# A change to a kernel

A Trainium2 kernel in raw Bass. Each change is traced through the code before it is run; then its result is given, and at the end why.

## The inputs

From the reference program:

~~~python
kernel_name = 'mk_decoder_preln_d1_seqx_r8_9c7a1d'
~~~

The reference program's inputs, by name, type and shape:

~~~text
x: float32 [4, 512, 128]
ctx_768: float32 [4, 32, 96]
L0_attn_W_q: float32 [128, 128]
L0_attn_W_dkv: float32 [128, 32]
L0_attn_W_uk: float32 [32, 128]
L0_attn_W_uv: float32 [32, 128]
L0_attn_W_o: float32 [128, 128]
L0_attn_ln_gamma: float32 [32]
L0_attn_ln_beta: float32 [32]
L0_xattn_Wq: float32 [128, 512]
L0_xattn_Wk: float32 [96, 512]
L0_xattn_Wv: float32 [96, 512]
L0_xattn_Wo: float32 [512, 128]
L0_xattn_bo: float32 [128]
L0_ffn_w_gate: float32 [352, 128]
L0_ffn_w_up: float32 [352, 128]
L0_ffn_w_down: float32 [128, 352]
~~~

## The kernel

This version passes the check below. Parts that the changes do not touch are left out, as marked.

~~~python
import concourse.bass as bass
from concourse import mybir
from contextlib import ExitStack
B, S, DM = 4, 512, 128
P = 128
NT = S // P
H, HD = 16, 8
LAT = 32
NG, GH = 4, 4
XH, XD, XK, CW = 8, 64, 32, 96
XI = XH * XD
FF = 352
BLK = 16
FFB = FF // BLK
WALL = 3 * P + 3 * P + FF
R = 4
RX = R + 1
G2 = 2
EPS = 1e-5
SCALE = float(HD) ** -0.5
XSCALE = float(XD) ** -0.5
ROUND = 1.5 * 2.0 ** 22
BIT_DOWN = 1.0 - 2.0 ** -24
NEG = -1.0e30
SPLIT = 6 * HD
Q_PARTS = [(0, 3), (0, 2), (0, 1)]
K_PARTS = [(0, 0, 0), (1, 1), (2,)]
OFF = [0, 512, 1024, 896]
def decoder_layer(nc, x, ctx_768, L0_attn_W_q, L0_attn_W_dkv, L0_attn_W_uk, L0_attn_W_uv, L0_attn_W_o,
# ... lines 30 to 32 left out
    ALU, ACT, AX = mybir.AluOpType, mybir.ActivationFunctionType, mybir.AxisListType
    parts_dram = nc.dram_tensor("parts_dram", (2, 6, H * HD, S), bf16).ap()
    ctx = ExitStack()
    with ctx:
        def sb(name, shape, dt=f32):
            return ctx.enter_context(nc.sbuf_tensor(name, shape, dt))
        def pb(name, cols=512, dt=f32):
            return ctx.enter_context(nc.psum_tensor(name, [P, cols], dt))
# ... lines 41 to 55 left out
        def early(shape):
            return carve("early", shape)
        def late(shape):
            return carve("late", shape)
        def sem(name):
            return ctx.enter_context(nc.semaphore(name))
        wq_in = sb("wq_in", [P, DM])
        wuk_in = sb("wuk_in", [P, DM])
        wq = sb("wq", [P, DM])
        wqr = sb("wqr", [P, DM])
        wdkv = sb("wdkv", [P, LAT])
        wuk = sb("wuk", [P, DM])
        wukr = sb("wukr", [P, DM])
# ... lines 69 to 71 left out
        beta = sb("beta", [LAT, 1])
        bo = sb("bo", [P, DM])
        cos = sb("cos", [P, S])
        sin = sb("sin", [P, S])
# ... lines 76 to 102 left out
        xn = sb("xn", [P, NT, DM])
        xnT = sb("xnT", [P, S])
        lat = sb("lat", [P, NT, LAT])
# ... lines 106 to 109 left out
        latn = sb("latn", [P, NT, LAT])
        latT = sb("latT", [P, S])
        turned = sb("turned", [P, 2, 2, S])
# ... lines 113 to 117 left out
        nmax = sb("nmax", [P, NT, GH])
# ... lines 119 to 156 left out
        reciph = sb("reciph", [P, R, FFB])
        dqhT = late([P, R, 3 * P])
        outr = sb("outr", [P, NT, DM])
        stp = [pb(f"stp{i}") for i in range(3)]
        mxp = [pb(f"mxp{i}") for i in range(2)]
        pvp = pb("pvp")
        misc = [pb(f"misc{i}") for i in range(2)]
        banks = misc + stp + mxp
        def bank_of(k, side):
            return side if k < LAST else 2 + k % NT
        names = """consts_ready zeros_ready attn_w_loaded ffn_w_loaded xattn_w_loaded
# ... lines 168 to 180 left out
        def wait(eng, name, value):
            if not isinstance(value, int):
                eng.wait_ge(s[name], value)
                eng.nop(nofuse=True)
            elif value > 0:
                eng.wait_ge(s[name], value)
# ... lines 187 to 191 left out
        def in_range(k):
            return 0 <= k < NSLOT
# ... lines 194 to 265 left out
        def _(pool):
# ... lines 267 to 281 left out
            def rstd_of(mv, var, rstd, name, sl, n):
                wait(pool, "mv" + name, n + 1)
                g.tensor_scalar(var[:, sl], mv[:, sl, 1], EPS, None, ALU.add).then_inc(s["var" + name], 1)
                wait(pool, "var" + name, n + 1)
                g.tensor_tensor(rstd[:, sl], var[:, sl], halfneg[:, sl], ALU.pow).then_inc(s["rstd" + name], 1)
            def rope_sum(b, side):
                n = 2 * b + side
                wait(pool, "turned_d", 2 * n + 2)
                g.tensor_tensor(roped[:, side, :], turned[:, side, 0, :], turned[:, side, 1, :], ALU.add)\
                    .then_inc(s["roped_d"], 1)
            def part_rest(b, side):
                n = 2 * b + side
                wait(pool, "high_d", n + 1)
                g.tensor_tensor(rest[:, side, :], roped[:, side, :], parts[:, side, 0, :], ALU.subtract)\
                    .then_inc(s["rest_d"], 1)
            def part_low(b, side):
                n = 2 * b + side
                wait(pool, "mid_d", n + 1)
                g.tensor_tensor(parts[:, side, 2, :], rest[:, side, :], parts[:, side, 1, :], ALU.subtract)\
                    .then_inc(s["low_d"], 1)
# ... lines 302 to 315 left out
            def stage_b(k, u):
                r = k % R
                if u == 4:
                    wait(pool, "xrden_d", k + 1)
                    wait(pool, "xprobT_mm", k - R + 1)
                    g.tensor_tensor(xprob[:, r, :].rearrange("p (h k) -> p h k", k=XK), xexp[:, r, :, :],
                                    spread(xrden[:, r, :], XK), ALU.mult).then_inc(s["xprob_d"], 1)
                if u == 7:
                    rstd_of(mv3, var3, rstd3, "3_d", slice(r, r + 1), k)
                if u == 9:
                    wait(pool, "recipx_d", k + 1)
                    wait(pool, "dqx_d", k - R + 1)
                    g.tensor_tensor(blocks(normx[:, r, :]), blocks(xn3[:, r, :]), spread(recipx[:, r, :], BLK),
                                    ALU.mult).then_inc(s["normx_d"], 1)
            def finish_fp4(norm, expo, scale, dst, sum_name, round_name, dq_name, n):
                wait(pool, sum_name, n + 1)
                g.tensor_tensor(norm, norm, expo, ALU.subtract).then_inc(s[round_name], 1)
                wait(pool, round_name, n + 1)
                g.tensor_tensor(blocks(dst), blocks(norm), spread(scale, BLK), ALU.mult).then_inc(s[dq_name], 1)
            def stage_c(k, u):
# ... lines 336 to 340 left out
                if u == 5:
                    wait(pool, "reciph_d", k + 1)
                    g.tensor_tensor(blocks(tanh[:, r, :]), blocks(hid[:, r, :]), spread(reciph[:, r, :], BLK),
                                    ALU.mult).then_inc(s["normh_d"], 1)
                if u == 7:
                    finish_fp4(tanh[:, r, :], gated[:, r, :], scaleh[:, r, :], hid[:, r, :], "sumh_d", "roundh_d",
                               "dqh_d", k)
            def project(b, g_, u):
                if (g_, u) == (0, 0):
                    rstd_of(mv1, var1, rstd1, "1_d", slice(0, NT), b)
                if (g_, u) == (0, 8):
                    rstd_of(mvl, varl, rstdl, "l_d", slice(0, NT), b)
                if (g_, u) == (1, 5):
                    rope_sum(b, 0)
                if (g_, u) == (1, 7):
                    part_rest(b, 0)
                if (g_, u) == (1, 8):
                    rope_sum(b, 1)
                if (g_, u) == (1, 9):
                    part_low(b, 0)
                if (g_, u) == (2, 0):
                    part_rest(b, 1)
                if (g_, u) == (2, 2):
                    part_low(b, 1)
            def set_up(n, u):
                if (n, u) == (0, 6):
                    pool.wait_ge(s["w_recip"], 1)
                    g.tensor_tensor(blocks(wnorm[:, :]), blocks(wraw[:, :]), spread(wrecip[:, :], BLK), ALU.mult)\
                        .then_inc(s["w_norm"], 1)
                if (n, u) == (1, 2):
                    finish_fp4(wnorm[:, :], wexp[:, :], wscale[:, :], wraw[:, :], "w_sum", "w_round", "w_dq", 0)
            for k in ((0, 0), (0, 8), (1, 5), (1, 7)):
                project(0, *k)
            pool.wait_ge(s["rest_d"], 1)
            g.memset(ks[32:SPLIT + 2, :, :], 1.0).then_inc(s["consts_ready"], 1)
            pool.wait_ge(s["consts_ready"], 3)
            g.memset(va[:, :, :, :], 0.0).then_inc(s["consts_ready"], 1)
            pool.wait_ge(s["consts_ready"], 4)
            g.memset(va[:, :, :, HD:HD + 1], 1.0).then_inc(s["consts_ready"], 1)
            for k in ((1, 9), (1, 8), (2, 0), (2, 2)):
                project(0, *k)
            g.memset(kx[:, :, :, :], 0.0)
            g.memset(vx[:, :, :, :], 0.0).then_inc(s["consts_ready"], 1)
            for n in range(NSLOT + 5):
# ... lines 385 to 399 left out
        def _(act):
            def copy(dst, src, scale=1.0):
                return nc.scalar.activation(dst, src, ACT.Copy, scale=scale)
# ... lines 403 to 411 left out
            def high_part(b, side):
                n = 2 * b + side
                wait(act, "roped_d", n + 1)
                wait(act, "parts_stored" + str(side), 48 * b)
                copy(parts[:, side, 0, :], roped[:, side, :]).then_inc(s["high_d"], 1)
            def mid_part(b, side):
                n = 2 * b + side
                wait(act, "rest_d", n + 1)
                copy(parts[:, side, 1, :], rest[:, side, :]).then_inc(s["mid_d"], 1)
            def project(b, g, u):
                if (g, u) == (0, 4):
                    act.wait_ge(s["xnT_mm"], b + 1)
                    copy(xnT[:, :], misc[1][:, :]).then_inc(s["xnT_d"], 1)
                if (g, u) == (0, 6):
                    act.wait_ge(s["lat_mm"], b + 1)
                    wait(act, "latn_d", b)
                    copy(lat[:, :, :], misc[0][:, 0:NT * LAT].rearrange("p (t l) -> p t l", l=LAT))\
                        .then_inc(s["lat_d"], 1)
                if (g, u) == (1, 1):
                    act.wait_ge(s["latT_mm"], b + 1)
                    wait(act, "v_mm", b)
                    nc.scalar.activation(latT[0:LAT, :], misc[1][0:LAT, :], ACT.Identity, bias=beta[:, :],
                                         scale=gamma[:, :]).then_inc(s["latT_d"], 1)
                if (g, u) == (1, 6):
                    high_part(b, 0)
                if (g, u) == (1, 8):
                    mid_part(b, 0)
                if (g, u) == (1, 9):
                    high_part(b, 1)
                if (g, u) == (2, 1):
                    mid_part(b, 1)
            def values_in(b):
                act.wait_ge(s["v_mm"], b + 1)
                wait(act, "pv_mm", NG * b)
                copy(va[:, :, :, 0:HD], misc[0][:, :].rearrange("p (t h d) -> p t h d", t=NT, d=HD))\
                    .then_inc(s["va_d"], 1)
            def set_up(step):
                m = misc[0]
                act.wait_ge(s["set_mm"], step + 1)
                if step == 0:
                    copy(contextT[:, :], m[0:CW, 0:P]).then_inc(s["set_evac"], 1)
                elif step in (1, 2):
                    src = m[:, :].rearrange("p (c k) -> p c k", c=XI // P)
                    dst = (kx, vx)[step - 1]
                    copy(dst[0:XD, 0, :, :], src[0:XD])
                    copy(dst[XD:P, 1, :, :], src[XD:P]).then_inc(s["set_evac"], 1)
                elif step == 3:
                    copy(xwqT[:, :, :], m[:, :].rearrange("p (c k) -> p c k", c=XI // P)).then_inc(s["set_evac"], 1)
                elif step in (4, 5):
                    for i in range(4):
                        last = copy(wqk[:, :, 4 * (step - 4) + i, :],
                                    m[:, i * P:(i + 1) * P].rearrange("p (b k) -> p b k", k=XK), XSCALE)
                    last.then_inc(s["set_evac"], 1)
                elif step in (6, 7):
                    copy(vwo[:, step - 6, :, :], m[:, :].rearrange("p (b n) -> p b n", b=B)).then_inc(s["set_evac"], 1)
                elif step in (8, 9):
                    copy(wguT[:, step - 8, :], m[:, 0:FF]).then_inc(s["set_evac"], 1)
                else:
                    copy(wdT[:, 0:2, :], m[:, 0:2 * P].rearrange("p (c n) -> p c n", c=2))
                    copy(wdT[0:FF - 2 * P, 2, :], m[0:FF - 2 * P, 2 * P:3 * P]).then_inc(s["set_evac"], 1)
            def exp_unit(n, u):
                act.wait_ge(s["st_mm"], 10 * n + u + 1)
                if u == 0:
                    wait(act, "pv_mm", n - 1)
                pair, k = u // 5, u % 5
                bank = stp[(10 * n + u) % 3]
                if k < 4:
                    at = 512 * (k % 2)
                    dst, src = probs[n % 2][:, 2 * pair + k // 2, at:at + 512], bank[:, :]
                else:
                    dst = probs[n % 2][:, 2 * pair:2 * pair + 2, 1024:1280]
                    src = bank[:, :].rearrange("p (h q) -> p h q", h=2)
                nc.scalar.activation(dst, src, ACT.Exp, scale=SCALE).then_inc(s["probs_d"], 1)
            def max_rows(n):
                act.wait_ge(s["nrows_mm"], n + 1)
                wait(act, "nrows_placed", 16 * n)
                copy(nrows[:, :], misc[1][0:2 * GH, 0:S // 2].bitcast(bf16)).then_inc(s["nrows_d"], 1)
            def values_out(n):
                act.wait_ge(s["pv_mm"], n + 1)
                wait(act, "oTT_mm", n - 1)
                copy(oT[:, n % G2, :], pvp[:, :]).then_inc(s["oT_d"], 1)
# ... lines 493 to 502 left out
            def stage_b(k, u):
                r = k % R
                if u == 2:
                    act.wait_ge(s["xsh_d"], k + 1)
                    wait(act, "xprob_d", k - R + 1)
                    nc.scalar.activation(xexp[:, r, :, :], xsh[:, r, :, :], ACT.Exp).then_inc(s["xexp_d"], 1)
                if u == 5:
                    act.wait_ge(s["xprobT_mm"], k + 1)
                    wait(act, "xo_mm", k - R + 1)
                    copy(xprobT[:, r, :], banks[bank_of(k, 0)][:, 0:2 * P]).then_inc(s["xprobT_d"], 1)
# ... lines 513 to 528 left out
                        .then_inc(s["dqhT_d"], 1)
            act.wait_ge(s["attn_w_loaded"], 16 * 9)
            act.wait_ge(s["consts_ready"], 2)
            for k in ((0, 4), (0, 6), (1, 1), (1, 6), (1, 8)):
                project(0, *k)
            act.wait_ge(s["consts_ready"], 5)
            values_in(0)
            project(0, 1, 9)
            project(0, 2, 1)
            max_rows(0)
            for n in range(NSLOT + 5):
                b, g = n // NG, n % NG
                for u in range(10):
# ... lines 542 to 546 left out
                        stage_b(k, u)
                    if b < B - 1:
                        project(b + 1, g, u)
                    if 0 < b < B and (g, u) == (0, 9):
                        values_in(b)
                    if (n, u) in SET_UP:
                        if SET_UP.index((n, u)) == 1:
                            act.wait_ge(s["consts_ready"], 6)
                        set_up(SET_UP.index((n, u)))
                    if u == 8 and in_range(n + 1):
                        max_rows(n + 1)
                    if u == 8 and in_range(n - 1):
                        values_out(n - 1)
# ... lines 560 to 562 left out
        def _(dve):
            v = nc.vector
            def row_stats(src, stats, mv, name, tiles, n, places=None):
                for t, at in zip(tiles, places or tiles):
                    last = v.bn_stats(stats[:, t, :], src[:, at, :])
                last.then_inc(s["stats" + name], 1)
                wait(dve, "stats" + name, n + 1)
                for t in tiles:
                    last = v.bn_aggr(mv[:, t, :], stats[:, t, :])
                last.then_inc(s["mv" + name], 1)
            def norm_rows(src, dst, mv, rstd, name, tiles, n, done, places=None):
                wait(dve, "rstd" + name, n + 1)
                for t, at in zip(tiles, places or tiles):
                    last = v.tensor_scalar(dst[:, t, :], src[:, at, :], mv[:, t, 0:1], rstd[:, t:t + 1],
                                           ALU.subtract, ALU.mult)
                last.then_inc(s[done], 1)
            def block_scale(src, scale, recip, max_name, scale_name, recip_name, n):
                v.tensor_reduce(scale, blocks(src), axis=AX.X, op=ALU.max, apply_absolute_value=True)\
                    .then_inc(s[max_name], 1)
                wait(dve, max_name, n + 1)
                v.tensor_scalar(scale, scale, 1.0 / 6.0, 1e-12, ALU.mult, ALU.max).then_inc(s[scale_name], 1)
                wait(dve, scale_name, n + 1)
                v.reciprocal(recip, scale).then_inc(s[recip_name], 1)
            def round_fp4(norm, expo, norm_name, exp_name, clamp_name, sum_name, n):
# ... lines 587 to 589 left out
                wait(dve, exp_name, n + 1)
                v.tensor_scalar(expo, expo, 1.0, ROUND, ALU.max, ALU.mult).then_inc(s[clamp_name], 1)
                wait(dve, clamp_name, n + 1)
                v.scalar_tensor_tensor(norm, norm, BIT_DOWN, expo, ALU.mult, ALU.add).then_inc(s[sum_name], 1)
            def turn(b, side, k):
                n = 4 * b + 2 * side + k
                dve.wait_ge(s["rope_mm"], n + 1)
                wait(dve, "low_d", 2 * b + side - 1)
                v.tensor_tensor(turned[:, side, k, :], misc[k][:, :], (cos, sin)[k][:, :], ALU.mult)\
                    .then_inc(s["turned_d"], 1)
            def project(b, g, u):
                if (g, u) == (0, 0):
                    dve.wait_ge(x_loaded[b], 16)
                    row_stats(xin[:, b], stats1, mv1, "1_d", range(NT), b)
                if (g, u) == (0, 2):
                    wait(dve, "xnT_mm", b)
                    norm_rows(xin[:, b], xn, mv1, rstd1, "1_d", range(NT), b, "xn_d")
                if (g, u) == (0, 8):
                    dve.wait_ge(s["lat_d"], b + 1)
                    row_stats(lat, statsl, mvl, "l_d", range(NT), b)
                if (g, u) == (1, 0):
                    wait(dve, "latT_mm", b)
                    norm_rows(lat, latn, mvl, rstdl, "l_d", range(NT), b, "latn_d")
                if g == 1 and u in (3, 4, 6, 7):
                    i = (3, 4, 6, 7).index(u)
                    turn(b, i // 2, i % 2)
            def turned_weights():
                for dst, turn_, src in ((wq, wqr, wq_in), (wuk, wukr, wuk_in)):
                    w = src[:, :].rearrange("p (h d) -> p d h", d=HD)
                    d = turn_[:, :].rearrange("p (d h) -> p d h", d=HD)
                    v.tensor_copy(dst[:, :].rearrange("p (d h) -> p d h", d=HD), w)
                    v.tensor_scalar(d[:, 0:HD // 2, :], w[:, HD // 2:HD, :], -1.0, None, ALU.mult)
                    last = v.tensor_copy(d[:, HD // 2:HD, :], w[:, 0:HD // 2, :])
                last.then_inc(s["w_turned"], 1)
            def set_up(n, u):
                if (n, u) == (0, 5):
                    dve.wait_ge(s["ffn_w_loaded"], 16 * 5)
                    block_scale(wraw[:, :], wscale[:, :], wrecip[:, :], "w_max", "w_scale", "w_recip", 0)
                if (n, u) == (0, 9):
                    round_fp4(wnorm[:, :], wexp[:, :], "w_norm", "w_exp", "w_clamp", "w_sum", 0)
            def max_unit(n, m):
                dve.wait_ge(s["mx_mm"], 12 * n + m + 1)
                if m == 0:
                    wait(dve, "nlow_d", n)
                i, h, k = MAX_UNITS[m]
                w = P * (i + 1)
                v.tensor_reduce(nmax[:, i, h:h + k], mxp[m % 2][:, 0:k * w].rearrange("p (h w) -> p h w", h=k),
                                axis=AX.X, op=ALU.max, negate=True).then_inc(s["nmax_d"], 1)
            def max_parts(n):
                dve.wait_ge(s["nmax_d"], 12 * (n + 1))
                wait(dve, "nrows_mm", n)
                v.tensor_copy(nparts[:, :, 0, :], nmax[:, :, :]).then_inc(s["nhigh_d"], 1)
                dve.wait_ge(s["nhigh_d"], n + 1)
                v.tensor_tensor(nparts[:, :, 1, :], nmax[:, :, :], nparts[:, :, 0, :], ALU.subtract)\
                    .then_inc(s["nlow_d"], 1)
# ... lines 645 to 667 left out
            def stage_b(k, u):
                r = k % R
                if u == 1:
                    dve.wait_ge(s["sim_mm"], k + 1)
                    sim = banks[bank_of(k, 0)][:, 0:XH * XK].rearrange("p (h k) -> p h k", k=XK)
                    v.tensor_reduce(xmax[:, r, :], sim, axis=AX.X, op=ALU.max).then_inc(s["xmax_d"], 1)
                    dve.wait_ge(s["xmax_d"], k + 1)
                    wait(dve, "xexp_d", k - R + 1)
                    v.tensor_tensor(xsh[:, r, :, :], sim, spread(xmax[:, r, :], XK), ALU.subtract)\
                        .then_inc(s["xsh_d"], 1)
                if u == 3:
                    dve.wait_ge(s["xexp_d"], k + 1)
                    v.tensor_reduce(xden[:, r, :], xexp[:, r, :, :], axis=AX.X, op=ALU.add).then_inc(s["xden_d"], 1)
                    dve.wait_ge(s["xden_d"], k + 1)
                    wait(dve, "xprob_d", k - R + 1)
                    v.reciprocal(xrden[:, r, :], xden[:, r, :]).then_inc(s["xrden_d"], 1)
                if u == 7:
                    dve.wait_ge(s["xo_mm"], k + 1)
                    dve.wait_ge(s["x1b_d"], k + 1)
                    wait(dve, "outr_d", k - RX + 1)
                    v.tensor_tensor(x2[:, k % RX, :], banks[bank_of(k, 0)][:, 0:DM], x1b[:, k % RX, :], ALU.add).then_inc(s["x2_d"], 1)
                    dve.wait_ge(s["x2_d"], k + 1)
                    row_stats(x2, stats3, mv3, "3_d", [r], k, [k % RX])
                if u == 9:
                    wait(dve, "normx_d", k - R + 1)
                    norm_rows(x2, xn3, mv3, rstd3, "3_d", [r], k, "xn3_d", [k % RX])
                    wait(dve, "xn3_d", k + 1)
                    wait(dve, "dqx_d", k - R + 1)
                    block_scale(xn3[:, r, :], scalex[:, r, :], recipx[:, r, :], "maxx_d", "scalex_d", "recipx_d", k)
# ... lines 697 to 720 left out
                        dve.wait_ge(stored[k % NT], 16 * (k // NT))
                    v.tensor_tensor(outr[:, k % NT, :], banks[bank_of(k, 1)][:, 0:DM], x2[:, k % RX, :], ALU.add)\
                        .then_inc(s["outr_d"], 1)
            project(0, 0, 0)
            project(0, 0, 2)
            dve.wait_ge(s["attn_w_loaded"], 16 * 9)
            turned_weights()
            for k in ((0, 8), (1, 0), (1, 3), (1, 4), (1, 6), (1, 7)):
                project(0, *k)
            for m in range(12):
                max_unit(0, m)
            max_parts(0)
            for n in range(NSLOT + 5):
                b, g = n // NG, n % NG
                for u in range(10):
                    for k in lot(n - 8):
# ... lines 737 to 746 left out
                        project(b + 1, g, u)
                    if b == 0:
                        set_up(n, u)
                    if in_range(n + 1):
                        for m in MAX_STEPS[u]:
                            max_unit(n + 1, m)
                        if u == 7:
                            max_parts(n + 1)
        @block.tensor
        def _(pe):
            mm, tr = nc.tensor.matmul, nc.tensor.transpose
            reader = [None, None] + 3 * [("probs_d", 10 * NSLOT)] + 2 * [("nmax_d", 12 * NSLOT)]
            def claim(bank, name, count):
                if reader[bank]:
                    wait(pe, *reader[bank])
                reader[bank] = (name, count)
                return banks[bank]
            def project(b, g, u):
                if (g, u) == (0, 4):
                    pe.wait_ge(s["xn_d"], b + 1)
                    m = claim(1, "xnT_d", b + 1)
                    for t in range(NT):
                        last = tr(m[:, t * P:(t + 1) * P], xn[:, t, :], ident[:, :])
                    last.then_inc(s["xnT_mm"], 1)
                if (g, u) == (0, 6):
                    pe.wait_ge(s["xnT_d"], b + 1)
                    m = claim(0, "lat_d", b + 1)
                    for t in range(NT):
                        last = mm(m[:, t * LAT:(t + 1) * LAT], xnT[:, t * P:(t + 1) * P], wdkv[:, :],
                                  start=True, stop=True)
                    last.then_inc(s["lat_mm"], 1)
                if (g, u) == (1, 1):
                    pe.wait_ge(s["latn_d"], b + 1)
                    m = claim(1, "latT_d", b + 1)
                    for t in range(NT):
                        last = tr(m[0:LAT, t * P:(t + 1) * P], latn[:, t, :], ident[:, :])
                    last.then_inc(s["latT_mm"], 1)
                if g == 1 and u in (3, 4, 6, 7):
                    i = (3, 4, 6, 7).index(u)
                    m = claim(i % 2, "turned_d", 4 * b + i + 1)
                    if i == 2:
                        pe.wait_ge(s["latT_d"], b + 1)
                    mm(m[:, :], (wq, wqr, wuk, wukr)[i][:, :], (xnT, latT)[i // 2][:, :], start=True, stop=True)\
                        .then_inc(s["rope_mm"], 1)
            def values_in(b):
                pe.wait_ge(s["latT_d"], b + 1)
                m = claim(0, "va_d", b + 1)
                for t in range(NT):
                    last = mm(m[:, t * P:(t + 1) * P], latT[:, t * P:(t + 1) * P], wuv[:, :], start=True, stop=True)
                last.then_inc(s["v_mm"], 1)
            def set_up(step):
                if step == 0:
                    pe.wait_ge(s["xattn_w_loaded"], 16 * 6)
                if step == 8:
                    pe.wait_ge(s["w_dq"], 1)
                wait(pe, "set_evac", step)
                m = claim(0, "set_evac", step + 1)
                if step == 0:
                    last = tr(m[0:CW, 0:P], context[:, :], ident[:, :])
                elif step in (1, 2):
                    for c in range(XI // P):
                        last = mm(m[:, c * P:(c + 1) * P], (xwk, xwv)[step - 1][:, c * P:(c + 1) * P],
                                  contextT[:, :], start=True, stop=True)
                elif step == 3:
                    for c in range(XI // P):
                        last = tr(m[:, c * P:(c + 1) * P], xwq[:, c * P:(c + 1) * P], ident[:, :])
                elif step in (4, 5):
                    for i in range(4):
                        h = 4 * (step - 4) + i
                        last = mm(m[:, i * P:(i + 1) * P], xwqT[:, h // 2, :], kx[:, h % 2, h // 2, :],
                                  start=True, stop=True)
                elif step in (6, 7):
                    for b in range(B):
                        for i in range(4):
                            h = 4 * (step - 6) + i
                            last = mm(m[32 * i:32 * i + 32, b * P:(b + 1) * P],
                                      vx[:, h % 2, h // 2, b * XK:(b + 1) * XK], xwo[:, h // 2, :],
                                      start=True, stop=True, tile_position=(0, 32 * i))
                elif step in (8, 9):
                    for c in range(3):
                        w = min(P, FF - c * P)
                        at = (3 * (step - 8) + c) * P
                        last = tr(m[:, c * P:c * P + w], wraw[0:w, at:at + P], ident[0:w, 0:w])
                else:
                    for c in range(3):
                        w = min(P, FF - c * P)
                        last = tr(m[0:w, c * P:(c + 1) * P], wraw[:, 6 * P + c * P:6 * P + c * P + w], ident[:, :])
                last.then_inc(s["set_mm"], 1)
            def max_unit(n, m):
                b, g = n // NG, n % NG
                if m == 0 and g in (0, 2):
                    pe.wait_ge(s["k_half" + str(g // 2)], 16 * (b + 1))
                    pe.wait_ge(s["q_half" + str(g // 2)], 16 * (b + 1))
                wait(pe, "nmax_d", 12 * n + m - 1)
                i, h0, k = MAX_UNITS[m]
                w = P * (i + 1)
                for h in range(h0, h0 + k):
                    bank = mxp[m % 2][:, (h - h0) * w:(h - h0 + 1) * w]
                    hh = GH * g + h
                    mm(bank, qs[0:SPLIT, hh, i * P:(i + 1) * P], ks[0:SPLIT, hh, 0:w], start=True, stop=False)
                    last = mm(bank[:, i * P:w], identb[:, :], causal[:, :], start=False, stop=True)
                last.then_inc(s["mx_mm"], 1)
            def max_rows(n):
                pe.wait_ge(s["nlow_d"], n + 1)
                m = claim(1, "nrows_d", n + 1)[0:2 * GH, 0:S // 2].bitcast(bf16)
                for t in range(NT):
                    last = tr(m[:, t * P:(t + 1) * P], nparts[:, t, :, :].rearrange("p a h -> p (a h)"),
                              identb[:, :])
                last.then_inc(s["nrows_mm"], 1)
            def score_unit(n, u):
                if u == 0:
                    pe.wait_ge(s["nrows_placed"], 16 * (n + 1))
                wait(pe, "probs_d", 10 * n + u - 2)
                bank = stp[(10 * n + u) % 3]
                pair, k = u // 5, u % 5
                h0 = GH * (n % NG) + 2 * pair
                if k < 4:
                    work = [(h0 + k // 2, j, OFF[j] % 512) for j in ((0,), (1, 3))[k % 2]]
                else:
                    work = [(h0, 2, 0), (h0 + 1, 2, 256)]
                for h, j, at in work:
                    last = mm(bank[:, at:at + S - P * j], ks[:, h, j * P:(j + 1) * P], qs[:, h, j * P:S],
                              start=True, stop=True)
                last.then_inc(s["st_mm"], 1)
            def values(n, j):
                if j == 0:
                    pe.wait_ge(s["masked_d"], 2 * (n + 1))
                    pe.wait_ge(s["va_d"], n // NG + 1)
                    wait(pe, "oT_d", n)
                for i in range(GH):
                    last = mm(pvp[32 * i:32 * i + 32, j * P:S], va[:, j, GH * (n % NG) + i, :],
                              probs[n % 2][:, i, OFF[j]:OFF[j] + S - P * j], start=(j == 0), stop=(j == NT - 1),
                              tile_position=(0, 32 * i))
                if j == NT - 1:
                    last.then_inc(s["pv_mm"], 1)
            def values_turned(n):
                pe.wait_ge(s["oT_d"], n + 1)
                m = claim(0, "att_d", n + 1)
                for t in range(NT):
# ... lines 886 to 902 left out
            def stage_b(k, u):
                r, b = k % R, k // NT
                if u == 1:
                    pe.wait_ge(s["xn2T_d"], k + 1)
                    m = claim(bank_of(k, 0), "xsh_d", k + 1)
                    mm(m[:, 0:XH * XK], xn2T[:, r, :], wqk[:, b, :, :].rearrange("p h k -> p (h k)"),
                       start=True, stop=True).then_inc(s["sim_mm"], 1)
                if u == 5:
                    pe.wait_ge(s["xprob_d"], k + 1)
                    m = claim(bank_of(k, 0), "xprobT_d", k + 1)
                    for c in range(2):
                        last = tr(m[:, c * P:(c + 1) * P], xprob[:, r, c * P:(c + 1) * P], ident[:, :])
                    last.then_inc(s["xprobT_mm"], 1)
                if u == 7:
                    pe.wait_ge(s["xprobT_d"], k + 1)
                    m = claim(bank_of(k, 0), "x2_d", k + 1)
                    for c in range(2):
                        last = mm(m[:, 0:DM], xprobT[:, r, c * P:(c + 1) * P], vwo[:, c, b, :],
                                  start=(c == 0), stop=(c == 1))
                    last.then_inc(s["xo_mm"], 1)
# ... lines 923 to 949 left out
                                  start=(c == 0), stop=(c == 2))
                    last.then_inc(s["down_mm"], 1)
            pe.wait_ge(s["consts_ready"], 2)
            project(0, 0, 4)
            pe.wait_ge(s["attn_w_loaded"], 16 * 9)
            project(0, 0, 6)
            pe.wait_ge(s["w_turned"], 1)
            for k in ((1, 3), (1, 4), (1, 1), (1, 6), (1, 7)):
                project(0, *k)
            values_in(0)
            for m in range(12):
                max_unit(0, m)
            max_rows(0)
            for n in range(NSLOT + 5):
                b, g = n // NG, n % NG
                for u in range(10):
                    if in_range(n):
# ... lines 967 to 976 left out
                        stage_b(k, u)
                    if b < B - 1:
                        project(b + 1, g, u)
                    if 0 < b < B and (g, u) == (0, 9):
                        values_in(b)
                    if (n, u) in SET_UP:
                        set_up(SET_UP.index((n, u)))
                    if in_range(n + 1):
                        for m in MAX_STEPS[u]:
                            max_unit(n + 1, m)
                        if u == 8:
                            max_rows(n + 1)
                    if in_range(n - 1) and u in (1, 3, 5, 7):
                        values(n - 1, u // 2)
NSLOT = B * NG
LAST = (B - 1) * NT
SPACE = 2 * RX * P + R * (9 * P + 4 * XH * XK + 3 * FF + 3 * P)
MAX_STEPS = [(0, 1), (2,), (3, 4), (5,), (6, 7), (8,), (9, 10), (11,), (), ()]
SET_UP = [(0, 0), (0, 1), (0, 2), (0, 5), (0, 7), (0, 8), (1, 0), (1, 1), (2, 0), (2, 2), (2, 5)]
MAX_UNITS = [(3, 0, 1), (3, 1, 1), (3, 2, 1), (3, 3, 1), (2, 0, 1), (2, 1, 1), (2, 2, 1), (2, 3, 1),
             (1, 0, 2), (1, 2, 2), (0, 0, 2), (0, 2, 2)]
_INS = ['x', 'ctx_768', 'L0_attn_W_q', 'L0_attn_W_dkv', 'L0_attn_W_uk', 'L0_attn_W_uv', 'L0_attn_W_o',
# ... lines 999 to 1007 left out
def kernel(**inputs):
# ... lines 1009 to 1014 left out
    cos, sin = rope_tables()
    for name, a in [(n, inputs[n]) for n in _INS] + [("rope_cos", cos), ("rope_sin", sin)]:
        a = _np.ascontiguousarray(a)
        arrays[f"in_{name}"] = a
        args[name] = nc.dram_tensor(f"in_{name}", a.shape, _mybir.dt.from_np(a.dtype), kind="ExternalInput").ap()
    args["out0"] = nc.dram_tensor("out_0", (B, S, DM), _mybir.dt.float32, kind="ExternalOutput").ap()
# ... lines 1021 to 1024 left out
~~~

## The check

Each version is built for the chip and then run in the instruction-level simulator with its race detector on. The run must end, and the outputs must be finite and agree with the reference within bounds. A version can fail by a data race, a semaphore race, a deadlock, NaN or inf, wrong values, a read of memory that it has not written, or a refusal by the build. The simulator fills memory that was never written with NaN and refuses most reads of bytes that still belong to an earlier tile.

## Change 1, to the kernel above

~~~diff
--- before.py
+++ after.py
@@ -157,11 +157,11 @@
         reciph = sb("reciph", [P, R, FFB])
         dqhT = late([P, R, 3 * P])
         outr = sb("outr", [P, NT, DM])
-        stp = [pb(f"stp{i}") for i in range(3)]
-        mxp = [pb(f"mxp{i}") for i in range(2)]
+        stp = [pb(f"stp{i}") for i in range(2)]
+        mxp = [pb(f"mxp{i}") for i in range(3)]
         pvp = pb("pvp")
         misc = [pb(f"misc{i}") for i in range(2)]
-        banks = misc + stp + mxp
+        banks = misc + stp + mxp + [pvp]
         def bank_of(k, side):
             return side if k < LAST else 2 + k % NT
         names = """consts_ready zeros_ready attn_w_loaded ffn_w_loaded xattn_w_loaded
@@ -346,21 +346,21 @@
                     finish_fp4(tanh[:, r, :], gated[:, r, :], scaleh[:, r, :], hid[:, r, :], "sumh_d", "roundh_d",
                                "dqh_d", k)
             def project(b, g_, u):
-                if (g_, u) == (0, 0):
+                if (g_, u) == WHEN["rstd"]:
                     rstd_of(mv1, var1, rstd1, "1_d", slice(0, NT), b)
-                if (g_, u) == (0, 8):
+                if (g_, u) == WHEN["lat_rstd"]:
                     rstd_of(mvl, varl, rstdl, "l_d", slice(0, NT), b)
-                if (g_, u) == (1, 5):
+                if (g_, u) == WHEN["sum0"]:
                     rope_sum(b, 0)
-                if (g_, u) == (1, 7):
+                if (g_, u) == WHEN["rest0"]:
                     part_rest(b, 0)
-                if (g_, u) == (1, 8):
+                if (g_, u) == WHEN["sum1"]:
                     rope_sum(b, 1)
-                if (g_, u) == (1, 9):
+                if (g_, u) == WHEN["low0"]:
                     part_low(b, 0)
-                if (g_, u) == (2, 0):
+                if (g_, u) == WHEN["rest1"]:
                     part_rest(b, 1)
-                if (g_, u) == (2, 2):
+                if (g_, u) == WHEN["low1"]:
                     part_low(b, 1)
             def set_up(n, u):
                 if (n, u) == (0, 6):
@@ -369,16 +369,16 @@
                         .then_inc(s["w_norm"], 1)
                 if (n, u) == (1, 2):
                     finish_fp4(wnorm[:, :], wexp[:, :], wscale[:, :], wraw[:, :], "w_sum", "w_round", "w_dq", 0)
-            for k in ((0, 0), (0, 8), (1, 5), (1, 7)):
-                project(0, *k)
+            for name in ("rstd", "lat_rstd", "sum0", "rest0"):
+                project(0, *WHEN[name])
             pool.wait_ge(s["rest_d"], 1)
             g.memset(ks[32:SPLIT + 2, :, :], 1.0).then_inc(s["consts_ready"], 1)
             pool.wait_ge(s["consts_ready"], 3)
             g.memset(va[:, :, :, :], 0.0).then_inc(s["consts_ready"], 1)
             pool.wait_ge(s["consts_ready"], 4)
             g.memset(va[:, :, :, HD:HD + 1], 1.0).then_inc(s["consts_ready"], 1)
-            for k in ((1, 9), (1, 8), (2, 0), (2, 2)):
-                project(0, *k)
+            for name in ("low0", "sum1", "rest1", "low1"):
+                project(0, *WHEN[name])
             g.memset(kx[:, :, :, :], 0.0)
             g.memset(vx[:, :, :, :], 0.0).then_inc(s["consts_ready"], 1)
             for n in range(NSLOT + 5):
@@ -419,26 +419,26 @@
                 wait(act, "rest_d", n + 1)
                 copy(parts[:, side, 1, :], rest[:, side, :]).then_inc(s["mid_d"], 1)
             def project(b, g, u):
-                if (g, u) == (0, 4):
+                if (g, u) == WHEN["xnT"]:
                     act.wait_ge(s["xnT_mm"], b + 1)
-                    copy(xnT[:, :], misc[1][:, :]).then_inc(s["xnT_d"], 1)
-                if (g, u) == (0, 6):
+                    copy(xnT[:, :], misc[0][:, :]).then_inc(s["xnT_d"], 1)
+                if (g, u) == WHEN["lat"]:
                     act.wait_ge(s["lat_mm"], b + 1)
                     wait(act, "latn_d", b)
                     copy(lat[:, :, :], misc[0][:, 0:NT * LAT].rearrange("p (t l) -> p t l", l=LAT))\
                         .then_inc(s["lat_d"], 1)
-                if (g, u) == (1, 1):
+                if (g, u) == WHEN["latT"]:
                     act.wait_ge(s["latT_mm"], b + 1)
                     wait(act, "v_mm", b)
-                    nc.scalar.activation(latT[0:LAT, :], misc[1][0:LAT, :], ACT.Identity, bias=beta[:, :],
+                    nc.scalar.activation(latT[0:LAT, :], misc[0][0:LAT, :], ACT.Identity, bias=beta[:, :],
                                          scale=gamma[:, :]).then_inc(s["latT_d"], 1)
-                if (g, u) == (1, 6):
+                if (g, u) == WHEN["high0"]:
                     high_part(b, 0)
-                if (g, u) == (1, 8):
+                if (g, u) == WHEN["mid0"]:
                     mid_part(b, 0)
-                if (g, u) == (1, 9):
+                if (g, u) == WHEN["high1"]:
                     high_part(b, 1)
-                if (g, u) == (2, 1):
+                if (g, u) == WHEN["mid1"]:
                     mid_part(b, 1)
             def values_in(b):
                 act.wait_ge(s["v_mm"], b + 1)
@@ -474,7 +474,7 @@
                 if u == 0:
                     wait(act, "pv_mm", n - 1)
                 pair, k = u // 5, u % 5
-                bank = stp[(10 * n + u) % 3]
+                bank = stp[u % 2]
                 if k < 4:
                     at = 512 * (k % 2)
                     dst, src = probs[n % 2][:, 2 * pair + k // 2, at:at + 512], bank[:, :]
@@ -529,12 +529,12 @@
                         .then_inc(s["dqhT_d"], 1)
             act.wait_ge(s["attn_w_loaded"], 16 * 9)
             act.wait_ge(s["consts_ready"], 2)
-            for k in ((0, 4), (0, 6), (1, 1), (1, 6), (1, 8)):
-                project(0, *k)
+            for name in ("xnT", "lat", "latT", "high0", "mid0"):
+                project(0, *WHEN[name])
             act.wait_ge(s["consts_ready"], 5)
             values_in(0)
-            project(0, 1, 9)
-            project(0, 2, 1)
+            project(0, *WHEN["high1"])
+            project(0, *WHEN["mid1"])
             max_rows(0)
             for n in range(NSLOT + 5):
                 b, g = n // NG, n % NG
@@ -547,13 +547,13 @@
                         stage_b(k, u)
                     if b < B - 1:
                         project(b + 1, g, u)
-                    if 0 < b < B and (g, u) == (0, 9):
+                    if 0 < b < B and (g, u) == (0, VALUES_IN):
                         values_in(b)
                     if (n, u) in SET_UP:
                         if SET_UP.index((n, u)) == 1:
                             act.wait_ge(s["consts_ready"], 6)
                         set_up(SET_UP.index((n, u)))
-                    if u == 8 and in_range(n + 1):
+                    if u == MAX_ROWS and in_range(n + 1):
                         max_rows(n + 1)
                     if u == 8 and in_range(n - 1):
                         values_out(n - 1)
@@ -591,28 +591,27 @@
                 v.tensor_scalar(expo, expo, 1.0, ROUND, ALU.max, ALU.mult).then_inc(s[clamp_name], 1)
                 wait(dve, clamp_name, n + 1)
                 v.scalar_tensor_tensor(norm, norm, BIT_DOWN, expo, ALU.mult, ALU.add).then_inc(s[sum_name], 1)
-            def turn(b, side, k):
-                n = 4 * b + 2 * side + k
-                dve.wait_ge(s["rope_mm"], n + 1)
+            def turn(b, i, side, k, bank):
+                dve.wait_ge(s["rope_mm"], 4 * b + i + 1)
                 wait(dve, "low_d", 2 * b + side - 1)
-                v.tensor_tensor(turned[:, side, k, :], misc[k][:, :], (cos, sin)[k][:, :], ALU.mult)\
+                v.tensor_tensor(turned[:, side, k, :], banks[bank][:, :], (cos, sin)[k][:, :], ALU.mult)\
                     .then_inc(s["turned_d"], 1)
             def project(b, g, u):
-                if (g, u) == (0, 0):
+                if (g, u) == WHEN["stats"]:
                     dve.wait_ge(x_loaded[b], 16)
                     row_stats(xin[:, b], stats1, mv1, "1_d", range(NT), b)
-                if (g, u) == (0, 2):
+                if (g, u) == WHEN["xn"]:
                     wait(dve, "xnT_mm", b)
                     norm_rows(xin[:, b], xn, mv1, rstd1, "1_d", range(NT), b, "xn_d")
-                if (g, u) == (0, 8):
+                if (g, u) == WHEN["lat_stats"]:
                     dve.wait_ge(s["lat_d"], b + 1)
                     row_stats(lat, statsl, mvl, "l_d", range(NT), b)
-                if (g, u) == (1, 0):
+                if (g, u) == WHEN["latn"]:
                     wait(dve, "latT_mm", b)
                     norm_rows(lat, latn, mvl, rstdl, "l_d", range(NT), b, "latn_d")
-                if g == 1 and u in (3, 4, 6, 7):
-                    i = (3, 4, 6, 7).index(u)
-                    turn(b, i // 2, i % 2)
+                for i, (when, side, k, bank) in enumerate(ROTARY):
+                    if (g, u) == when:
+                        turn(b, i, side, k, bank)
             def turned_weights():
                 for dst, turn_, src in ((wq, wqr, wq_in), (wuk, wukr, wuk_in)):
                     w = src[:, :].rearrange("p (h d) -> p d h", d=HD)
@@ -633,7 +632,7 @@
                     wait(dve, "nlow_d", n)
                 i, h, k = MAX_UNITS[m]
                 w = P * (i + 1)
-                v.tensor_reduce(nmax[:, i, h:h + k], mxp[m % 2][:, 0:k * w].rearrange("p (h w) -> p h w", h=k),
+                v.tensor_reduce(nmax[:, i, h:h + k], mxp[m % 3][:, 0:k * w].rearrange("p (h w) -> p h w", h=k),
                                 axis=AX.X, op=ALU.max, negate=True).then_inc(s["nmax_d"], 1)
             def max_parts(n):
                 dve.wait_ge(s["nmax_d"], 12 * (n + 1))
@@ -721,15 +720,17 @@
                         dve.wait_ge(stored[k % NT], 16 * (k // NT))
                     v.tensor_tensor(outr[:, k % NT, :], banks[bank_of(k, 1)][:, 0:DM], x2[:, k % RX, :], ALU.add)\
                         .then_inc(s["outr_d"], 1)
-            project(0, 0, 0)
-            project(0, 0, 2)
+            project(0, *WHEN["stats"])
+            project(0, *WHEN["xn"])
             dve.wait_ge(s["attn_w_loaded"], 16 * 9)
             turned_weights()
-            for k in ((0, 8), (1, 0), (1, 3), (1, 4), (1, 6), (1, 7)):
-                project(0, *k)
+            for when in (WHEN["lat_stats"], WHEN["latn"], *(rotary[0] for rotary in ROTARY)):
+                project(0, *when)
             for m in range(12):
                 max_unit(0, m)
             max_parts(0)
+            for m in range(3):
+                max_unit(1, m)
             for n in range(NSLOT + 5):
                 b, g = n // NG, n % NG
                 for u in range(10):
@@ -747,47 +748,47 @@
                         project(b + 1, g, u)
                     if b == 0:
                         set_up(n, u)
-                    if in_range(n + 1):
-                        for m in MAX_STEPS[u]:
-                            max_unit(n + 1, m)
-                        if u == 7:
-                            max_parts(n + 1)
+                    for ahead, m in MAX_STEPS[u]:
+                        if in_range(n + 1 + ahead):
+                            max_unit(n + 1 + ahead, m)
+                    if u == MAX_PARTS and in_range(n + 1):
+                        max_parts(n + 1)
         @block.tensor
         def _(pe):
             mm, tr = nc.tensor.matmul, nc.tensor.transpose
-            reader = [None, None] + 3 * [("probs_d", 10 * NSLOT)] + 2 * [("nmax_d", 12 * NSLOT)]
+            reader = [None, None] + 2 * [("probs_d", 10 * NSLOT)] + 3 * [("nmax_d", 12 * NSLOT)] + [None]
             def claim(bank, name, count):
                 if reader[bank]:
                     wait(pe, *reader[bank])
                 reader[bank] = (name, count)
                 return banks[bank]
             def project(b, g, u):
-                if (g, u) == (0, 4):
+                if (g, u) == WHEN["xnT"]:
                     pe.wait_ge(s["xn_d"], b + 1)
-                    m = claim(1, "xnT_d", b + 1)
+                    m = claim(0, "xnT_d", b + 1)
                     for t in range(NT):
                         last = tr(m[:, t * P:(t + 1) * P], xn[:, t, :], ident[:, :])
                     last.then_inc(s["xnT_mm"], 1)
-                if (g, u) == (0, 6):
+                if (g, u) == WHEN["lat"]:
                     pe.wait_ge(s["xnT_d"], b + 1)
                     m = claim(0, "lat_d", b + 1)
                     for t in range(NT):
                         last = mm(m[:, t * LAT:(t + 1) * LAT], xnT[:, t * P:(t + 1) * P], wdkv[:, :],
                                   start=True, stop=True)
                     last.then_inc(s["lat_mm"], 1)
-                if (g, u) == (1, 1):
+                if (g, u) == WHEN["latT"]:
                     pe.wait_ge(s["latn_d"], b + 1)
-                    m = claim(1, "latT_d", b + 1)
+                    m = claim(0, "latT_d", b + 1)
                     for t in range(NT):
                         last = tr(m[0:LAT, t * P:(t + 1) * P], latn[:, t, :], ident[:, :])
                     last.then_inc(s["latT_mm"], 1)
-                if g == 1 and u in (3, 4, 6, 7):
-                    i = (3, 4, 6, 7).index(u)
-                    m = claim(i % 2, "turned_d", 4 * b + i + 1)
-                    if i == 2:
-                        pe.wait_ge(s["latT_d"], b + 1)
-                    mm(m[:, :], (wq, wqr, wuk, wukr)[i][:, :], (xnT, latT)[i // 2][:, :], start=True, stop=True)\
-                        .then_inc(s["rope_mm"], 1)
+                for i, (when, side, k, bank) in enumerate(ROTARY):
+                    if (g, u) == when:
+                        m = claim(bank, "turned_d", 4 * b + i + 1)
+                        if side == 1:
+                            pe.wait_ge(s["latT_d"], b + 1)
+                        mm(m[:, :], ((wq, wqr), (wuk, wukr))[side][k][:, :], (xnT, latT)[side][:, :],
+                           start=True, stop=True).then_inc(s["rope_mm"], 1)
             def values_in(b):
                 pe.wait_ge(s["latT_d"], b + 1)
                 m = claim(0, "va_d", b + 1)
@@ -837,11 +838,11 @@
                 if m == 0 and g in (0, 2):
                     pe.wait_ge(s["k_half" + str(g // 2)], 16 * (b + 1))
                     pe.wait_ge(s["q_half" + str(g // 2)], 16 * (b + 1))
-                wait(pe, "nmax_d", 12 * n + m - 1)
+                wait(pe, "nmax_d", 12 * n + m - 2)
                 i, h0, k = MAX_UNITS[m]
                 w = P * (i + 1)
                 for h in range(h0, h0 + k):
-                    bank = mxp[m % 2][:, (h - h0) * w:(h - h0 + 1) * w]
+                    bank = mxp[m % 3][:, (h - h0) * w:(h - h0 + 1) * w]
                     hh = GH * g + h
                     mm(bank, qs[0:SPLIT, hh, i * P:(i + 1) * P], ks[0:SPLIT, hh, 0:w], start=True, stop=False)
                     last = mm(bank[:, i * P:w], identb[:, :], causal[:, :], start=False, stop=True)
@@ -856,8 +857,8 @@
             def score_unit(n, u):
                 if u == 0:
                     pe.wait_ge(s["nrows_placed"], 16 * (n + 1))
-                wait(pe, "probs_d", 10 * n + u - 2)
-                bank = stp[(10 * n + u) % 3]
+                wait(pe, "probs_d", 10 * n + u - 1)
+                bank = stp[u % 2]
                 pair, k = u // 5, u % 5
                 h0 = GH * (n % NG) + 2 * pair
                 if k < 4:
@@ -872,7 +873,7 @@
                 if j == 0:
                     pe.wait_ge(s["masked_d"], 2 * (n + 1))
                     pe.wait_ge(s["va_d"], n // NG + 1)
-                    wait(pe, "oT_d", n)
+                    claim(PV_BANK, "oT_d", n + 1)
                 for i in range(GH):
                     last = mm(pvp[32 * i:32 * i + 32, j * P:S], va[:, j, GH * (n % NG) + i, :],
                               probs[n % 2][:, i, OFF[j]:OFF[j] + S - P * j], start=(j == 0), stop=(j == NT - 1),
@@ -950,16 +951,18 @@
                                   start=(c == 0), stop=(c == 2))
                     last.then_inc(s["down_mm"], 1)
             pe.wait_ge(s["consts_ready"], 2)
-            project(0, 0, 4)
+            project(0, *WHEN["xnT"])
             pe.wait_ge(s["attn_w_loaded"], 16 * 9)
-            project(0, 0, 6)
+            project(0, *WHEN["lat"])
             pe.wait_ge(s["w_turned"], 1)
-            for k in ((1, 3), (1, 4), (1, 1), (1, 6), (1, 7)):
-                project(0, *k)
+            for when in (ROTARY[0][0], ROTARY[1][0], WHEN["latT"], ROTARY[2][0], ROTARY[3][0]):
+                project(0, *when)
             values_in(0)
             for m in range(12):
                 max_unit(0, m)
             max_rows(0)
+            for m in range(3):
+                max_unit(1, m)
             for n in range(NSLOT + 5):
                 b, g = n // NG, n % NG
                 for u in range(10):
@@ -977,22 +980,31 @@
                         stage_b(k, u)
                     if b < B - 1:
                         project(b + 1, g, u)
-                    if 0 < b < B and (g, u) == (0, 9):
+                    if 0 < b < B and (g, u) == (0, VALUES_IN):
                         values_in(b)
                     if (n, u) in SET_UP:
                         set_up(SET_UP.index((n, u)))
-                    if in_range(n + 1):
-                        for m in MAX_STEPS[u]:
-                            max_unit(n + 1, m)
-                        if u == 8:
-                            max_rows(n + 1)
+                    for ahead, m in MAX_STEPS[u]:
+                        if in_range(n + 1 + ahead):
+                            max_unit(n + 1 + ahead, m)
+                    if u == MAX_ROWS and in_range(n + 1):
+                        max_rows(n + 1)
                     if in_range(n - 1) and u in (1, 3, 5, 7):
                         values(n - 1, u // 2)
 NSLOT = B * NG
 LAST = (B - 1) * NT
 SPACE = 2 * RX * P + R * (9 * P + 4 * XH * XK + 3 * FF + 3 * P)
-MAX_STEPS = [(0, 1), (2,), (3, 4), (5,), (6, 7), (8,), (9, 10), (11,), (), ()]
-SET_UP = [(0, 0), (0, 1), (0, 2), (0, 5), (0, 7), (0, 8), (1, 0), (1, 1), (2, 0), (2, 2), (2, 5)]
+MAX_STEPS = [((0, 3), (0, 4)), ((0, 5),), ((0, 6),), ((0, 7), (0, 8)), ((0, 9),), ((0, 10), (0, 11)), (), (),
+             ((1, 0), (1, 1)), ((1, 2),)]
+MAX_PARTS, MAX_ROWS = 6, 7
+WHEN = {"stats": (0, 0), "rstd": (0, 0), "xn": (0, 2), "xnT": (0, 3), "lat": (0, 6), "lat_stats": (0, 7),
+        "lat_rstd": (0, 8), "latn": (1, 0), "latT": (1, 3),
+        "sum0": (1, 0), "high0": (1, 1), "rest0": (1, 2), "mid0": (1, 4), "low0": (1, 5),
+        "sum1": (1, 9), "high1": (2, 0), "rest1": (2, 1), "mid1": (2, 2), "low1": (2, 3)}
+PV_BANK = 7
+ROTARY = [((0, 8), 0, 1, 1), ((0, 9), 0, 0, PV_BANK), ((1, 6), 1, 0, 0), ((1, 8), 1, 1, 1)]
+VALUES_IN = 8
+SET_UP = [(0, 1), (0, 4), (0, 8), (1, 1), (1, 4), (1, 8), (2, 3), (2, 6), (3, 3), (3, 6), (3, 8)]
 MAX_UNITS = [(3, 0, 1), (3, 1, 1), (3, 2, 1), (3, 3, 1), (2, 0, 1), (2, 1, 1), (2, 2, 1), (2, 3, 1),
              (1, 0, 2), (1, 2, 2), (0, 0, 2), (0, 2, 2)]
 _INS = ['x', 'ctx_768', 'L0_attn_W_q', 'L0_attn_W_dkv', 'L0_attn_W_uk', 'L0_attn_W_uv', 'L0_attn_W_o',
~~~

### Trace

1. Hunks in order.
- PSUM: `stp` 3→2, `mxp` 2→3, and `banks` gains `pvp`. Numbering becomes misc 0,1; stp 2,3; mxp 4,5,6; pvp 7.
- Pool, ACT, DVE and PE `project`: literal (g,u) pairs become `WHEN` and `ROTARY`. xnT and latT move from misc[1] to misc[0].
- `exp_unit`/`score_unit`: bank `stp[u % 2]`, wait `probs_d` 10n+u-1.
- `turn` takes i, side, k, bank. Rotary product 1 goes to bank 7.
- `max_unit`: `mxp[m % 3]`, wait `nmax_d` 12n+m-2. Three units of slot n+2 run ahead, with three more in the prologue.
- `max_parts` moves to u=6, `max_rows` to u=7, `values_in` to u=8, and `SET_UP` is spread out to (3,8).
- `values`: `wait(pe, "oT_d", n)` becomes `claim(PV_BANK, "oT_d", n + 1)`.

2. PSUM space. 2+3+1+2 = 8 tensors of one 2 KiB bank each, and there are 8 banks. It fits.

3. Score banks. With G = 10n+u, 10 is even, so u%2 = G%2 on both engines. G=0 and G=1 wait on nothing. G=2 waits `probs_d` 1, so exp 0 has read stp0. G=15 (n=1,u=5) waits 14, and exp 13 was the last reader of stp1. G=159 waits 158, covering exp 157. The two-bank rotation is exactly covered.

4. Max banks. G = 12n+m, and 12 is divisible by 3, so m%3 = G%3. G=3 waits `nmax_d` 1, G=12 waits 10 (unit 9 read, same bank 0), and G=191 waits 189 (unit 188 read). Trip counts: the prologue runs 0..11 and (1,0..2); iteration n runs units 3..11 of n+1, then 0..2 of n+2. At n=14, slot 15 gets 3..11 and slot 16 is out of range; at n=15 nothing runs. The total is 192, matching the tail reader `("nmax_d", 12 * NSLOT)`.

5. Is `nmax` overwritten before its parts are taken? At iteration 0, DVE runs units 3..11 of slot 1 by u=5, then `max_parts(1)` at u=6 waits `nmax_d` 24, which is met. At u=8 `max_unit(2,0)` waits `nlow_d` 2, given by `max_parts(1)`. In the prologue `max_unit(1,0)` waits `nlow_d` 1, after `max_parts(0)`. `dve.wait_ge(s["nmax_d"], 12 * (n + 1))` therefore never counts units of the following slot by mistake. `nparts` is still guarded by `nrows_mm`.

6. Are `qs`/`ks` loaded for the units run ahead? `max_unit(1,0..2)` uses heads 4..6, in the half for which `max_unit(0,0)` waited. Slot 2 unit 0, now at iteration 0 u=8, waits `k_half1` and `q_half1` 16. Slot 4 unit 0 runs at iteration 2 u=8 and waits for half 0 at 32. Its parts end at low1 (2,3), before that point. Overwriting half 0 needs slot 1's scores, `st_mm` 20, already issued. Slot 6 at iteration 4 u=8 needs slot 3's scores, 40, also issued. The waits inside `load_stacks`, `store_parts` and `place_max` are left out; a wait on scores not yet issued at u=8 would hang, but no printed line indicates one.

7. Rotary order. ROTARY yields i=0 (q, sin, bank 1), i=1 (q, cos, bank 7), i=2 (k, cos, bank 0), i=3 (k, sin, bank 1). PE picks `((wq, wqr), (wuk, wukr))[side][k]` and DVE picks `(cos, sin)[k]`, so k=1 pairs the turned weight with sin on both. `rope_sum` waits 2n+2: 4b+2 for side 0 is i=0,1, and 4b+4 for side 1 is all four. The swapped order within q is harmless because both products are awaited. The write-after-read on `turned` still has `low_d` 2b+side-1.

8. Can the rotary product destroy attention values in bank 7? At iteration 4, `values(3, j)` runs at u=1,3,5,7 and the reader becomes `("oT_d", 4)`. ACT `values_out(3)` runs at u=8. PE at (0,9) claims 7, waits `oT_d` 4, writes, and sets the reader to `turned_d` 10 (b=2: 8+1+1). DVE reads at (0,9). `values(4,0)` at iteration 5 u=1 claims and waits `turned_d` 10. At iteration 0 the reader is `turned_d` 2 from the prologue. Both directions are closed by `claim`. `oT_d` n is implied for every later `values`, either directly or through the rotary claim.

9. Bank 0 with xnT and latT. PE claims 0 and ACT reads `misc[0]` in both places. lat then claims it after `xnT_d`. Prologue on PE: xnT on 0, lat on 0, rotary0 on 1 (reader None), rotary1 on 7 (None), latT on 0 after `lat_d` 1, rotary2 on 0 after `latT_d` 1, rotary3 on 1 after `turned_d` 1, values_in on 0 after `turned_d` 3. DVE does lat_stats, latn, then the turns; ACT does xnT, lat, latT, high0. No cycle forms.

10. Order across engines in the loop. stats (0,0), rstd (0,0), xn (0,2), xnT (0,3), lat (0,6), lat_stats (0,7), lat_rstd (0,8), latn (1,0), latT (1,3), rotary2 (1,6) follow their producers. So do turn (0,9), sum0 (1,0), high0 (1,1), rest0 (1,2), mid0 (1,4), low0 (1,5), and turn (1,8), sum1 (1,9), high1 (2,0), rest1 (2,1), mid1 (2,2), low1 (2,3). No engine meets two keys in reversed dependency order. PE, ACT and DVE place project before max work in each step.

11. Does the earlier high0 overwrite `parts` still being stored? `wait(act, "parts_stored" + str(side), 48 * b)` remains. The guard on `parts_dram` reuse is left out.

12. values_in at u=8. ACT waits `pv_mm` 4b; `values(4b-1,3)` is issued at u=7, before PE's u=8. `va` is thus free, and `values(4b,0)` waits `va_d`. latT for the next batch at (1,3) waits `v_mm`, which values_in at (0,8) has supplied.

13. Set-up. Step 1 at (0,4) still carries `consts_ready` 6 by index. Step 8 at (3,3) waits `w_dq`, made by Pool at (1,2). Step 10 at (3,8) precedes the decoder stages, which need the attention of slot 3, whose values run in iteration 4. Late buffers carved over early ones depend on PE results issued after set-up; `carve` itself is left out.

14. Tail banks. For k≥12 `bank_of` gives 2..5. Initial readers are probs on 2,3 and nmax on 4..6, matching the new list. Bank 7 is never chosen there.

15. Bank 0 at u=3 against stage_a and values_turned. If their reader stood at a later step than the claim, DVE could be stuck in its max units while PE waits. `normalise` and `stage_a` are left out, so this remains a risk without evidence.

16. Weighing. No printed line yields a fault. The riskiest new access is rotary product 1 in `pvp`, closed by `claim(bank, "turned_d", 4 * b + i + 1)` after the `oT_d` reader. The residual risk is a hang through unseen waits. The forecast is a pass.

Verdict before the run: it passes the check (chance of passing: 80 in 100).

### Result

The version passed the check.

## Why change 1 passed

A near version failed with a data race:

~~~text
RaceCondition: Single-core race (core 0)
WRITE(latn) without proper synchronization with prior op WRITE(latn) which is DVE instruction #27, but this WRITE is only synchronized with DVE instructions through #26.
Prior Instruction I-1836 : DVE TensorScalarPtr wait:S[rstdl_d]>=1 out=[dt.float32@latn_set:[[128, 128], [1, 32]]] in=[dt.float32@lat_set:[[128, 128], [1, 32]], dt.float32@mvl_set:[[8, 128], [1, 1]], dt.float32@rstdl_set:[[4, 128], [1, 1]]] op0=AluOpType.subtract reverse0=False op1=AluOpType.mult reverse1=False apply_transpose=False is_tensor_scalar_addr=False is_scalar_tensor_tensor=False is_tensor_tensor_scan=False negate_second_output=False 
[cut]
~~~

From that version to this one:

~~~diff
--- before.py
+++ after.py
@@ -999,5 +999,5 @@
 MAX_PARTS, MAX_ROWS = 6, 7
 WHEN = {"stats": (0, 0), "rstd": (0, 0), "xn": (0, 2), "xnT": (0, 3), "lat": (0, 6), "lat_stats": (0, 7),
-        "lat_rstd": (0, 8), "latn": (0, 9), "latT": (1, 3),
+        "lat_rstd": (0, 8), "latn": (1, 0), "latT": (1, 3),
         "sum0": (1, 0), "high0": (1, 1), "rest0": (1, 2), "mid0": (1, 4), "low0": (1, 5),
         "sum1": (1, 9), "high1": (2, 0), "rest1": (2, 1), "mid1": (2, 2), "low1": (2, 3)}
~~~

The `project` helpers run every action whose key equals `(g, u)`, and the prologue calls them once per name. A key shared by two actions of one engine therefore runs both, twice. The changed DVE prologue is exposed, since it calls `WHEN["latn"]` and then every `rotary[0]`.

In the near version `latn` was `(0, 9)`, which is also the key of `ROTARY[1]`. The `latn` call ran `norm_rows` and `turn` for product 1, and the later rotary call ran both again. The second `norm_rows` had no guard: `wait(dve, "latT_mm", b)` with b = 0 emits nothing, and `rstdl_d` >= 1 was already met. Hence the message: a write to `latn` that is unordered with an earlier DVE write to `latn`, which itself carries `S[rstdl_d]>=1`.

With `"latn": (1, 0)` the DVE keys are (0,0), (0,2), (0,7), (1,0), (0,8), (0,9), (1,6), (1,8), all different. The printed keys of Pool, ACT and PE are distinct within each engine too, so each prologue call runs one action.

The deciding fact comes from the code. That DVE program order alone does not satisfy the checker comes from the message. The Trainium skill's VectorE page likewise says that the DRAIN does not make a same-engine read-after-write safe. The repeat would also raise `latn_d` and `turned_d` once too often, so later waits could pass early; that is not run.

On a chip. No chip run of this version is shown, and a pass in the simulator leaves that open.

The trace in hindsight. The forecast was right. Steps 3, 4, 7 and 8 closed the bank rotations and `pvp` with counts that recount correctly.

The gap is in steps 9 and 10: they listed the prologue's actions and the keys' dependency order but never asked whether two keys of one engine coincide, which is what the near version broke. Step 10's list does contain the distinct (0,9) and (1,0).

Steps 6, 11, 13 and 15 rested in part on left-out code (`load_stacks`, `store_parts`, `place_max`, `carve`, `normalise`, `stage_a`). The pass settles the hang doubts of steps 6 and 15 for the simulator only.

To carry over. When literal step keys become table entries that select actions by equality, and a prologue calls the selector once per entry, check that the keys are distinct within each engine; a shared key runs both actions twice, and for batch 0 the waits with value 0 guard nothing.
